# A change to a kernel

A Trainium2 kernel in raw Bass for eight cores. Each change is traced through the code before it is run; then its result is given, and at the end why.

## The inputs

From the reference program:

~~~python
kernel_name = 'mk_decoder_preln_d1_seqx_r8_8889a7'
~~~

The reference program's inputs, by name, type and shape, before any split over the cores:

~~~text
x: float32 [8, 256, 256]
ctx_2048: float32 [8, 1601, 256]
L0_attn_Wq: float32 [256, 2048]
L0_attn_Wk: float32 [256, 512]
L0_attn_Wv: float32 [256, 512]
L0_attn_Wo: float32 [2048, 256]
L0_xattn_q_w: float32 [256, 256]
L0_xattn_q_b: float32 [256]
L0_xattn_k_w: float32 [256, 256]
L0_xattn_k_b: float32 [256]
L0_xattn_v_w: float32 [256, 256]
L0_xattn_v_b: float32 [256]
L0_xattn_k_img_w: float32 [256, 256]
L0_xattn_k_img_b: float32 [256]
L0_xattn_v_img_w: float32 [256, 256]
L0_xattn_v_img_b: float32 [256]
L0_xattn_o_w: float32 [256, 256]
L0_xattn_o_b: float32 [256]
L0_xattn_norm_q_w: float32 [256]
L0_xattn_norm_k_w: float32 [256]
L0_xattn_norm_k_img_w: float32 [256]
L0_ffn_Wr: float32 [256, 8]
L0_ffn_Wg: float32 [8, 256, 256]
L0_ffn_Wu: float32 [8, 256, 256]
L0_ffn_Wd: float32 [8, 256, 256]
~~~

## The kernel

This version passes the check below. Parts that the changes do not touch are left out, as marked.

~~~python
import concourse.bass as bass
from concourse import mybir
from contextlib import ExitStack
F32 = mybir.dt.float32
BF16 = mybir.dt.bfloat16
F32R = mybir.dt.float32r
I32 = mybir.dt.int32
ALU = mybir.AluOpType
ACT = mybir.ActivationFunctionType
X_AXIS = mybir.AxisListType.X
P = 128
CORES, S, D = 8, 256, 256
NT = S // P
FT = D // P
LN_EPS, RMS_EPS = 1e-5, 1e-6
HQ, HKV, HD, WIN = 16, 4, 128, 64
NBLK = S // WIN
NSTEP = NBLK * 2
P_RING = 4
NH, XD = 16, 16
N_TXT, N_IMG = 1344, 257
NKEY = N_TXT + N_IMG
KT_TILES = -(-NKEY // P)
LAST = NKEY - (KT_TILES - 1) * P
MIX = N_TXT // P
HALF = N_TXT - MIX * P
NG = 4
HH = NH // 2
PHASES = [(0, 0), (1, 0), (0, 1), (1, 1)]
NPH = len(PHASES)
XSTEP = NPH * KT_TILES
PARTS = [(0, 0), (1, 0), (2, 0), (0, 1), (1, 1), (0, 2), (1, 2)]
QSLOT = [(0, 3), (3, 5), (5, 7)]
NPART = len(PARTS)
KROWS = XD * NPART
XROWS = KROWS + 2
MAXN = N_TXT // 3
MAX_CHUNKS = [(0, MAXN), (MAXN, MAXN), (2 * MAXN, MAXN), (N_TXT, N_IMG)]
NCHK = len(MAX_CHUNKS)
NO_SCORE = -3e38
XP_RING = 3
KW_RING = 3
CHUNKS = [(0, 2), (2, 4), (4, 6), (6, 8), (8, 10), (10, 11), (11, 13)]
NCH = len(CHUNKS)
NORM_BATCHES = [(0, 6), (6, 13)]
VW = XD + 1
E, F = 8, 256
W_RING = 4
W_RAW = 2
NEWTON = 3
def kinds_of(t):
    return [(0, 0, P)] if t < MIX else [(0, 0, HALF), (1, HALF, P)] if t == MIX else [(1, 0, key_count(t))]
def chunk_of(t):
    return next((j, t - t0) for j, (t0, t1) in enumerate(CHUNKS) if t0 <= t < t1)
def v_slots(t):
    return (t,) if t < MIX else (MIX, MIX + 1) if t == MIX else (t + 1,)
def key_count(t):
    return LAST if t == KT_TILES - 1 else P
def chunk_keys(j):
    return CHUNKS[j][0] * P, min(CHUNKS[j][1] * P, NKEY)
def key_kinds(j):
    k0, k1 = chunk_keys(j)
    return [(w, max(k0, a), min(k1, b)) for w, a, b in ((0, 0, N_TXT), (1, N_TXT, NKEY)) if max(k0, a) < min(k1, b)]
COPIED = [(0, 2, 3, 5, 6), (3,), (3,), (3,)]
COPIES = [(ph, h) for ph in range(NPH) for h in COPIED[ph]]
def maxima(ph):
    out, behind = [], []
    for h in range(HH):
        units = [("mx", ph, h, c) for c in range(NCHK)]
        out += units[:2] + behind + units[2:]
        behind = [("hm", ph, h)] if h in COPIED[ph] else []
    return out + behind
FRONT = [(("ak", 0), 0), (("ak", 1), 1), (("aq", 0), 1), (("aq", 1), 1), (("ak", 2), 1), (("ak", 3), 2), (("vt", 0), 1), (("vt", 1), 0),
         (("aq", 2), 1), (("aq", 3), 2), (("aq", 4), 1), (("kind",), 0), (("aq", 5), 1), (("aq", 6), 0), (("aq", 7), 0)]
class Context:
    def __init__(self):
        self.made, self.squared = 0, 0
        self.after = [(6, g) for g in ([("kr", 0)], [], [("sc", 0)], [("kt", 0), ("sc", 1), ("ks", 0)],
                                       [("kp", 0), ("kt", 1), ("sc", 2), ("ks", 1)], [("kp", 1), ("kt", 2), ("ks", 2)])]
        self.after += [(13, g) for g in ([("kr", 1), ("kp", 2)], [], [("sc", 3)], [("kt", 3), ("sc", 4)],
                                         [("ks", 3), ("kt", 4), ("sc", 5)], [("ks", 4), ("kt", 5), ("kp", 3), ("sc", 6)],
                                         [("ks", 5), ("kt", 6), ("kp", 4)], [("ks", 6), ("kp", 5)],
                                         [("kp", 6), ("krow",)] + [("kd", g) for g in range(NG)])]
    def product(self):
        t = self.made
        self.made += 1
        j, i = chunk_of(t)
        last = t + 1 == CHUNKS[j][1]
        return [("kv", t)] + self.squares(t) + ([("ct", j + 2)] if last and j + 2 < NCH else [])
    def squares(self, until):
        out = [("sq", t) for t in range(self.squared, until)]
        self.squared = until
        return out
    def next(self):
        if not self.after or self.after[0][0] > self.made:
            return []
        need, group = self.after.pop(0)
        return (self.squares(need) if self.squared < need else []) + group
def schedule():
    context = Context()
    ev = [("ln",), ("ct", 0)] + context.product() + [("xt",), ("ct", 1)]
    for e, keys in FRONT:
        for _ in range(keys):
            ev += context.product()
        ev += [e] + context.next()
    early = maxima(0)
    def some(n):
        return [early.pop(0) for _ in range(min(n, len(early)))]
    behind = {3: [("o", 0, 0), ("o", 0, 1)], 4: [("o", 0, 2), ("o", 0, 3), ("x1", 0)], 5: [("xa", 0), ("xT", 0)], 6: [("q", 0), ("qsq", 0)],
# ... lines 110 to 120 left out
    ev += [("o", 1, 0), ("o", 1, 1), ("v", NSTEP - 1), ("qx", 0, 0), ("qx", 0, 1)]
    ev += [("o", 1, 2), ("qx", 0, 2), ("qx", 0, 3)] + some(8) + [("o", 1, 3)] + some(4) + [("x1", 1)]
    ev += some(5) + [("xa", 1)] + some(2) + [("xT", 1)] + some(2) + [("q", 1), ("qsq", 1)]
    ev += some(len(early)) + [("mred", 0), ("mpost", 0), ("qr", 1), ("wd", 0), ("wd", 1), ("wrd",), ("xb", 0), ("xb", 1)]
    mid = {s: [] for s in range(XSTEP)}
    end = {s: [] for s in range(XSTEP + 1)}
    for ph in range(1, NPH):
        s0, s1 = max(0, KT_TILES * (ph - 1) - 3), KT_TILES * ph - 3
        units = maxima(ph)
        for i, e in enumerate(units):
            at, part = divmod(i * (s1 - s0) * 3 // len(units), 3)
            (mid if part == 0 else end)[s0 + at].append(e)
        end[s1 - 1] += [("mred", ph)]
        end[s1] += [("mpost", ph)]
    for at, steps in ((2, [("qx", 1, 0), ("qx", 1, 1)]), (4, [("qx", 1, 2), ("qx", 1, 3)])):
        end[at] += steps
    for ph in range(NPH - 1):
        mid[KT_TILES * (ph + 1) + 2] += [("otr", ph)]
    for at, steps in ((30, [("atr", 0)]), (32, [("oproj", 0)]), (33, [("ln3", 0)]), (35, [("cT", 0)])):
        end[at] += steps
    for e, at in ((0, 14), (1, 24), (2, 32), (3, 40)):
        end[at] += [("ws", e), ("wd", e + W_RAW)]
    end[45] += [("wr",)]
# ... lines 144 to 147 left out
        if s and s % KT_TILES == 0:
            ev += [("oev", s // KT_TILES - 1)]
        ev += end[s]
    ev += [("pv", XSTEP - 1), ("oev", NPH - 1), ("otr", NPH - 1), ("atr", 1), ("oproj", 1), ("ln3", 1), ("cT", 1)]
    for e in range(E + 1):
        if e < E:
            ev += [("gu", e)]
# ... lines 155 to 163 left out
                ev += [("wd", e - 1 + W_RING + W_RAW)]
    return ev
SCHEDULE = schedule()
MISC1 = dict.fromkeys(("ct", "kv", "kt", "xT", "q", "qx", "mx", "mpost"), (6, 7))
MISC3 = dict.fromkeys(("mx", "mpost", "xT", "q", "qx", "otr", "atr", "oproj", "cT"), (4, 5, 7))
BANKS = [MISC1 | dict.fromkeys(("xt", "ak", "aq", "vt", "v"), (4, 5)) | {"s": (0, 1), "t": (2, 3)},
         MISC1 | {"v": (4,), "o": (5,), "s": (0, 1), "t": (2, 3), "mx": (0, 1, 2, 3)},
         MISC3 | {"st": (0, 2), "gu": (0, 2), "router": (7,), "dn": (4, 5)}]
O_BANK = 6
def bank_uses():
    used, turn, place, stretch, before = [0] * 8, {}, {}, 0, None
# ... lines 175 to 187 left out
PLACE, USED_BEFORE = bank_uses()
def decoder_layer(nc, a, out):
    ctx = ExitStack()
    with ctx:
        def sb(name, shape, dt=F32, stack=ctx):
            return stack.enter_context(nc.sbuf_tensor(name, shape, dt))
        def sem(name):
            return ctx.enter_context(nc.semaphore(name))
        X = sb("X", [P, NT, D])
        ident = sb("ident", [P, P])
# ... lines 198 to 209 left out
        Vc = sb("Vc", [P, KT_TILES + 1, NH, VW])
        ks01_made = sb("ks01_made", [P, 4 * NKEY])
        ks23_wq = sb("ks23_wq", [P, 4 * NKEY])
        KS = [m[:, :].bitcast(BF16).rearrange("p (g h n) -> p g h n", g=2, h=4) for m in (ks01_made, ks23_wq)]
        QS = sb("QS", [P, NG, 4, S], BF16)
# ... lines 215 to 220 left out
        qparts = sb("qparts", [P, NT, NH, NPART, XD], BF16)
        sumsq_q = sb("sumsq_q", [P, NT])
        q_rstd = sb("q_rstd", [P, NT])
        xmax = sb("xmax", [P, NPH, HH, NCHK])
        mtop = sb("mtop", [P, 2, HH])
        mneg = sb("mneg", [P, 2 * HH])
        mT = sb("mT", [2 * HH, P], BF16)
        junk = sb("junk", [P, D])
        with ExitStack() as sa:
            XT = sb("XT", [P, FT, S], stack=sa)
# ... lines 231 to 237 left out
            XN = made[:, at[5]:at[5] + NT * D].rearrange("p (t n) -> p t n", t=NT)
# ... lines 239 to 243 left out
            VT = wv_vt[:, FT * HKV * HD:].rearrange("p (h n) -> p h n", h=HKV)
            kw = wv_vt[:, 0:KW_RING * FT * 2 * P].rearrange("p (r f n) -> p r f n", r=KW_RING, f=FT)
            wo = sb("wo", [P, HQ, D], stack=sa)
            QT = sb("QT", [P, NBLK, HQ, WIN], stack=sa)
            KT = sb("KT", [P, HKV, S], stack=sa)
            V = sb("V", [P, 3, HKV * HD], stack=sa)
            PA = sb("PA", [P, P_RING, 512], stack=sa)
            PT = sb("PT", [P, 2, 512], stack=sa)
            OT = sb("OT", [P, HQ, S], stack=sa)
# ... lines 253 to 263 left out
        with ExitStack() as sc:
            attnT = sb("attnT", [P, FT, S], stack=sc)
            XN3 = sb("XN3", [P, NT, D], stack=sc)
# ... lines 267 to 270 left out
            PX = sb("PX", [P, XP_RING, 2, 512], stack=sc)
            Osb = sb("Osb", [P, 2, S], stack=sc)
            copied = sb("copied", [P, 2, NCHK - 1, MAXN], BF16, stack=sc)
            attn = sb("attn", [P, NT, D], stack=sc)
            oinv = sb("oinv", [P, 2, 2, 4], stack=sc)
            otmp = sb("otmp", [P, 2, 2, 64], stack=sc)
# ... lines 277 to 289 left out
        psum = ctx.enter_context(nc.psum_tensor("psum", [P, 8, 512], F32))
# ... lines 291 to 312 left out
        copied_part, copied_max = sem("copied_part"), sem("copied_max")
        mneg_ready, m_rows = sem("mneg_ready"), sem("m_rows")
        pv_done, o_evac, attn_part = sem("pv_done"), sem("o_evac"), sem("attn_part")
# ... lines 316 to 318 left out
        c_xn, c_xhi, c_shift, c_exp = sem("c_xn"), sem("c_xhi"), sem("c_shift"), sem("c_exp")
# ... lines 320 to 322 left out
        def wait_full(eng, *e):
            b, n = PLACE[e]
            eng.wait_ge(bank_full[b], n + 1)
        def wait_read(eng, *e):
            b, n = PLACE[e]
            eng.wait_ge(bank_free[b], n + 1)
        def wait_all_read(eng, steps):
            last = {}
            for e in steps:
                b, n = PLACE[e]
                last[b] = max(last.get(b, 0), n + 1)
            for b, n in sorted(last.items()):
                eng.wait_ge(bank_free[b], n)
        def link_on(eng, semaphore):
            count = [0]
            def link(ins):
                count[0] += 1
                ins.then_inc(semaphore, 1)
                eng.wait_ge(semaphore, count[0])
            return link
        @block.sync
        def _(sp):
            def load_heads(w, n, h0, h1, done):
                sp.dma_start(w[:, :, h0 * HD:h1 * HD],
                             a[n][:, h0 * HD:h1 * HD].rearrange("(f p) n -> p f n", p=P)).then_inc(done, 16)
            def wt(name):
                return a[name].rearrange("(f p) n -> p f n", p=P)
            c_ = a["ctx"]
            def load_text(t0, t1, done):
                sp.dma_start(ctxk[:, t0:t1, :], c_[N_IMG + t0 * P:N_IMG + t1 * P, :].rearrange("(t p) d -> p t d", p=P)).then_inc(done, 16)
# ... lines 353 to 355 left out
            def load_kv(i, s):
                sp.dma_start(xkv_w[i][:, :, 0:D], wt(f"wT_k{s}")).then_inc(load_xkv[i], 16)
                sp.dma_start(xkv_w[i][:, :, D:2 * D], wt(f"wT_v{s}")).then_inc(load_xkv[i], 16)
                sp.dma_start(xkv_b[i][:, 0:D], a[f"L0_xattn_k{s}_b"].partition_broadcast(P)).then_inc(load_xkv[i], 16)
                sp.dma_start(xkv_b[i][:, D:2 * D], a[f"L0_xattn_v{s}_b"].partition_broadcast(P)).then_inc(load_xkv[i], 16)
# ... lines 361 to 386 left out
            for e in SCHEDULE:
                kind_, arg = e[0], e[1:]
                if kind_ == "krow":
                    sp.wait_ge(kind_cast, 1)
                    wait_all_read(sp, [("kv", t) for t in range(KT_TILES)])
                    wait_all_read(sp, [("ak", k) for k in range(2)])
                    sp.wait_ge(k_split, NCH)
                    for half in range(2):
                        sp.dma_start(KS[half][KROWS:XROWS, :, :, :].rearrange("p g h n -> p (g h) n"),
                                     kind.unsqueeze(1).to_broadcast([2, NH // 2, NKEY])).then_inc(kind_rows, 16)
                elif kind_ == "kd":
                    g = arg[0]
                    half, r = divmod(g, 2)
                    for i, (pk, _) in enumerate(PARTS):
                        sp.dma_start(KS[half][XD * i:XD * (i + 1), r, :, :], kp[64 * r:64 * r + 64, pk, half, :]).then_inc(ks_loaded[g], 16)
                elif kind_ == "mpost":
                    wait_read(sp, *e)
                    half, qt = PHASES[arg[0]]
                    sp.dma_start(QS[KROWS:XROWS, 2 * half:2 * half + 2, :, qt * P:(qt + 1) * P].rearrange("p g h n -> p (g h) n"),
                                 mT[:, :]).then_inc(m_rows, 16)
                elif kind_ == "wrd":
                    sp.dma_start(wr[:, :, :], a["L0_ffn_Wr"].rearrange("(f p) n -> p f n", p=P)).then_inc(load_r, 16)
                    sp.dma_start(tri[:, :, :], a["c_tri"]).then_inc(load_r, 16)
# ... lines 410 to 423 left out
        def _(pe):
            def product(dst, stationary, moving, first, last):
                for k, (s_, m_) in enumerate(((0, 0), (0, 1), (1, 0))):
                    mm = pe.matmul(dst, stationary(s_), moving(m_), start=first and k == 0, stop=last and k == 2)
                return mm
            def project(dst, w, head):
                for f in range(FT):
                    mm = pe.matmul(dst, w[:, f, head * HD:(head + 1) * HD], XT[:, f, :], start=(f == 0), stop=(f == FT - 1))
                return mm
            pe.wait_ge(load_ident, 16)
            OBv = bank[O_BANK].rearrange("p (k q) -> p k q", k=2)
            for e in SCHEDULE:
# ... lines 436 to 561 left out
                                       identb[:, :], start=True, stop=True)
                    mm.then_inc(done, 1)
                elif kind_ == "mx":
                    ph, h, c = arg
                    half, qt = PHASES[ph]
                    g = 2 * half + h // 4
                    if (h % 4, c) == (0, 0):
                        pe.wait_ge(ks_loaded[g], 16 * NPART)
                        wait_read(pe, "qx", qt, g)
                    k0, kn = MAX_CHUNKS[c]
                    pe.matmul(dst[:, 0:kn], QS[0:KROWS, g, h % 4, qt * P:(qt + 1) * P], KS[half][0:KROWS, h // 4, h % 4, k0:k0 + kn],
                              start=True, stop=True).then_inc(done, 1)
                elif kind_ == "mpost":
                    pe.wait_ge(mneg_ready, arg[0] + 1)
                    pe.transpose(dst[0:2 * HH, 0:P], mneg[:, :], ident[:, :]).then_inc(done, 1)
                elif kind_ == "st":
                    s = arg[0]
                    ph, t = divmod(s, KT_TILES)
                    half, qt = PHASES[ph]
                    kn = key_count(t)
                    if s < 2:
                        pe.wait_ge(bank_free[b + 1], USED_BEFORE[b + 1])
                    if s == 0:
                        pe.wait_ge(kind_rows, 32)
                    if t == 0:
                        pe.wait_ge(m_rows, 16 * (ph + 1))
                    for h in range(HH):
                        mm = pe.matmul(psum[0:kn, b + h // 4, (h % 4) * P:(h % 4 + 1) * P], KS[half][0:XROWS, h // 4, h % 4, t * P:t * P + kn],
                                       QS[0:XROWS, 2 * half + h // 4, h % 4, qt * P:(qt + 1) * P], start=True, stop=True)
                    mm.then_inc(done, 1)
                elif kind_ == "pv":
                    s = arg[0]
                    ph, t = divmod(s, KT_TILES)
                    half = PHASES[ph][0]
                    kn = key_count(t)
                    if s == 0:
                        pe.wait_ge(bank_free[O_BANK], USED_BEFORE[O_BANK])
                        wait_all_read(pe, [("kv", k) for k in range(KT_TILES)])
                    if t == 0 and ph:
                        pe.wait_ge(o_evac, ph)
                    wait_read(pe, "st", s)
                    for v in v_slots(t):
                        for h in range(HH):
                            gg, r = divmod(h, 4)
                            mm = pe.matmul(OBv[32 * r:32 * r + VW, v // (MIX + 1), gg * P:(gg + 1) * P], Vc[0:kn, v, HH * half + h, :],
                                           PX[0:kn, s % XP_RING, gg, r * P:(r + 1) * P],
                                           start=(v == 0 and gg == 0), stop=(v == KT_TILES and gg == 1), skip_group_check=True,
                                           tile_position=(0, 32 * r))
                    mm.then_inc(pv_done, 1)
                elif kind_ == "otr":
                    pe.wait_ge(o_evac, arg[0] + 1)
                    for kd in range(2):
                        for gg in range(2):
                            o = (2 * kd + gg) * P
                            mm = pe.transpose(dst[:, o:o + P], Osb[:, kd, gg * P:(gg + 1) * P], ident[:, :])
                    mm.then_inc(done, 1)
                elif kind_ == "atr":
                    u = arg[0]
                    pe.wait_ge(attn_part, 2 * (u + 1))
                    for f in range(FT):
                        mm = pe.transpose(dst[:, f * P:(f + 1) * P], attn[:, u, f * P:(f + 1) * P], ident[:, :])
                    mm.then_inc(done, 1)
                elif kind_ == "oproj":
                    u = arg[0]
                    pe.wait_ge(load_xo, 32)
                    wait_read(pe, "atr", u)
                    for f in range(FT):
                        mm = pe.matmul(dst[:, 0:D], attnT[:, f, u * P:(u + 1) * P], xo_w[:, f, :], start=(f == 0), stop=(f == FT - 1))
                    mm.then_inc(done, 1)
                elif kind_ == "cT":
                    u = arg[0]
                    pe.wait_ge(c_xn, u + 1)
                    for f in range(FT):
                        mm = pe.transpose(dst[:, f * P:(f + 1) * P], XN3[:, u, f * P:(f + 1) * P], ident[:, :])
                    mm.then_inc(done, 1)
# ... lines 637 to 643 left out
                elif kind_ == "gu":
                    ex = arg[0]
                    if ex == 0:
                        wait_all_read(pe, [("cT", u) for u in range(NT)])
                    pe.wait_ge(w_lo, ex + 1)
                    for j in range(2):
# ... lines 650 to 663 left out
        def _(act):
            act.wait_ge(sums_cleared, 2)
            for e in SCHEDULE:
# ... lines 667 to 727 left out
                elif kind_ == "xT":
                    u = arg[0]
                    wait_full(act, *e)
                    act.activation(xT[:, :, u * P:(u + 1) * P], src[:, 0:D].rearrange("p (f n) -> p f n", f=FT), ACT.Copy).then_inc(done, 1)
                elif kind_ == "qsq":
                    u = arg[0]
                    wait_read(act, "q", u)
                    if u == 0:
                        act.wait_ge(sq_done, KT_TILES)
                    else:
                        act.wait_ge(qsq_done, u)
                    act.activation(junk[:, :], qraw[:, u, :], ACT.Square, accum_out=sumsq_q[:, u:u + 1]).then_inc(qsq_done, 1)
                elif kind_ == "qr":
                    u = arg[0]
                    for i, (s0, s1) in enumerate(QSLOT):
                        act.wait_ge(q_parts, 3 * u + i + 1)
                        act.activation(qparts[:, u, :, s0 + 1:s1, :],
                                       qparts[:, u, :, s0:s0 + 1, :].to_broadcast([P, NH, s1 - s0 - 1, XD]), ACT.Copy).then_inc(q_copied, 1)
                elif kind_ == "qx":
                    u, g = arg
                    wait_full(act, *e)
                    act.activation(QS[0:KROWS, g, :, u * P:(u + 1) * P], src[0:KROWS, :].rearrange("p (h n) -> p h n", h=4),
                                   ACT.Copy).then_inc(done, 1)
                elif kind_ == "mx" and arg[:2] in COPIES and arg[2] < NCHK - 1:
                    i = COPIES.index(arg[:2])
                    wait_full(act, *e)
                    if i >= 2:
                        act.wait_ge(copied_max, i - 1)
                    act.activation(copied[:, i % 2, arg[2], :], src[:, 0:MAXN], ACT.Copy).then_inc(done, 1)
                elif kind_ == "st":
                    s = arg[0]
                    kn = key_count(s % KT_TILES)
                    wait_full(act, *e)
                    if s >= XP_RING:
                        act.wait_ge(pv_done, s - XP_RING + 1)
                    act.activation(PX[0:kn, s % XP_RING, :, :], psum[0:kn, b:b + 2, :], ACT.Exp, scale=float(XD) ** -0.5).then_inc(done, 1)
                elif kind_ == "oev":
                    g = arg[0]
                    act.wait_ge(pv_done, KT_TILES * (g + 1))
                    if g:
                        wait_full(act, "otr", g - 1)
                    act.activation(Osb[:, :, :], bank[O_BANK].rearrange("p (k q) -> p k q", k=2), ACT.Copy).then_inc(o_evac, 1)
                elif kind_ == "atr":
                    wait_full(act, *e)
                    act.activation(attnT[:, :, arg[0] * P:(arg[0] + 1) * P], src[:, 0:D].rearrange("p (f n) -> p f n", f=FT), ACT.Copy).then_inc(done, 1)
                elif kind_ == "wr":
                    act.wait_ge(load_r, 32)
                    act.activation(wrp[:, 0, :, :], wr[:, :, :], ACT.Copy).then_inc(wr_split, 1)
                elif kind_ == "ws" and arg[0] >= W_RING:
                    ex = arg[0]
# ... lines 778 to 797 left out
        def _(dve):
# ... lines 799 to 816 left out
            def layer_norm(tiles, dst):
                t0, t1 = tiles[0], tiles[-1] + 1
                for t in tiles:
                    ins = dve.bn_stats(stats[:, t, :], X[:, t, :])
                link(ins)
                for t in tiles:
                    ins = dve.bn_aggr(meanvar[:, t, :], stats[:, t, :])
                link(ins)
                inverse_root(meanvar[:, t0:t1, 1], 1.0, LN_EPS, len(tiles), rstd[:, t0:t1])
                for t in tiles:
                    ins = dve.tensor_scalar(dst[:, t, :], X[:, t, :], meanvar[:, t, 0:1], rstd[:, t:t + 1], ALU.subtract, ALU.mult)
                return ins
# ... lines 829 to 831 left out
            for e in SCHEDULE:
# ... lines 833 to 915 left out
                elif kind_ == "q":
                    u = arg[0]
                    wait_full(dve, *e)
                    dve.tensor_tensor(qraw[:, u, :], src[:, 0:D], xq_b[:, :], ALU.add).then_inc(done, 1)
                elif kind_ == "qr":
                    u = arg[0]
# ... lines 922 to 933 left out
                    dve.wait_ge(q_parts, 3 * u + 2)
                    dve.tensor_tensor(part[2], res, part[1], ALU.subtract).then_inc(q_parts, 1)
                elif kind_ == "mx":
                    ph, h, c = arg
                    if (ph, h) in COPIES and c < NCHK - 1:
                        continue
                    wait_full(dve, *e)
                    dve.tensor_reduce(xmax[:, ph, h, c:c + 1], src[:, 0:MAX_CHUNKS[c][1]], X_AXIS, ALU.max).then_inc(done, 1)
                elif kind_ == "hm":
                    wait_all_read(dve, [("mx",) + arg + (c,) for c in range(NCHK - 1)])
                    text = copied[:, COPIES.index(arg) % 2, :, :].rearrange("p c n -> p (c n)")
                    dve.tensor_scalar(text, text, NO_SCORE, NO_SCORE, ALU.max, ALU.max, accum_out=xmax[:, arg[0], arg[1], 0:1]).then_inc(copied_max, 1)
                elif kind_ == "mred":
                    ph = arg[0]
                    copies = sum(p <= ph for p, _ in COPIES)
                    dve.wait_ge(copied_max, copies)
                    wait_all_read(dve, [u for u in maxima(ph) if u[0] == "mx"])
                    dve.tensor_reduce(mtop[:, 0, :], xmax[:, ph, :, 0:NCHK - 1], X_AXIS, ALU.max)
                    link(dve.tensor_copy(mtop[:, 1, :], xmax[:, ph, :, NCHK - 1]))
                    dve.tensor_scalar(mneg[:, :], mtop[:, :, :].rearrange("p k h -> p (k h)"), -1.0, None, ALU.mult).then_inc(mneg_ready, 1)
                elif kind_ == "mpost":
                    ph = arg[0]
                    wait_full(dve, *e)
                    if ph:
                        dve.wait_ge(m_rows, 16 * ph)
                    dve.tensor_copy(mT[:, :], src[0:2 * HH, 0:P]).then_inc(done, 1)
                elif kind_ == "otr":
                    half, qt = PHASES[arg[0]]
                    wait_full(dve, *e)
                    ov = src.rearrange("p (k g h d) -> p k g h d", k=2, g=2, h=4)
                    link(dve.reciprocal(oinv[:, :, :, :], ov[:, :, :, :, XD]))
                    for kd in range(2):
                        ins = dve.tensor_tensor(otmp[:, kd, :, :].rearrange("p g (h d) -> p g h d", h=4), ov[:, kd, :, :, 0:XD],
                                                oinv[:, kd, :, :].unsqueeze(3).to_broadcast([P, 2, 4, XD]), ALU.mult)
                    ins.then_inc(done, 1)
                    wait_read(dve, *e)
                    dve.tensor_tensor(attn[:, qt, P * half:P * (half + 1)], otmp[:, 0, :, :].rearrange("p g n -> p (g n)"),
                                      otmp[:, 1, :, :].rearrange("p g n -> p (g n)"), ALU.add).then_inc(attn_part, 1)
                elif kind_ == "oproj":
                    u = arg[0]
                    wait_full(dve, *e)
                    dve.wait_ge(x_biased, u + 1)
                    dve.tensor_tensor(X[:, u, :], X[:, u, :], src[:, 0:D], ALU.add).then_inc(done, 1)
                elif kind_ == "ln3":
                    wait_read(dve, "oproj", arg[0])
                    layer_norm([arg[0]], XN3).then_inc(c_xn, 1)
                elif kind_ == "cT":
                    u = arg[0]
                    dve.wait_ge(c_xhi, u + 1)
                    dve.tensor_tensor(XT3[:, 1, :, u * P:(u + 1) * P], src[:, 0:D].rearrange("p (f n) -> p f n", f=FT),
                                      XT3[:, 0, :, u * P:(u + 1) * P].bitcast(F32), ALU.subtract).then_inc(done, 1)
                elif kind_ == "router":
                    wait_full(dve, *e)
                    lv = src[:, 0:NT * E].rearrange("p (t e) -> p t e", e=E)
                    link(dve.tensor_reduce(top[:, :], lv, X_AXIS, ALU.max))
                    dve.tensor_tensor(logit[:, :, :], lv, top[:, :].unsqueeze(2).to_broadcast([P, NT, E]), ALU.subtract).then_inc(c_shift, 1)
                elif kind_ == "gates":
                    dve.wait_ge(c_exp, 1)
# ... lines 992 to 1027 left out
            def inverse_root(src, scale, eps, y):
                n = y.shape[1]
                v, t = (k[:, 0:n] for k in pool_newton)
                link(pool.tensor_scalar(v, src, scale, eps, ALU.mult, ALU.add))
                link(pool.tensor_tensor(y, v, minus_half[:, 0:n], ALU.pow))
                link(pool.tensor_tensor(t, y, y, ALU.mult))
                link(pool.tensor_tensor(t, t, v, ALU.mult))
                link(pool.tensor_scalar(t, t, -0.5, 1.5, ALU.mult, ALU.add))
                return pool.tensor_tensor(y, y, t, ALU.mult)
# ... lines 1037 to 1083 left out
def kernel(**inputs):
# ... lines 1085 to 1087 left out
    def constants():
        r = _np.arange(P)[:, None] % WIN
        k = _np.arange(P)[None, :]
        own = (k < WIN) & (k <= r)
        std = (k >= r + 1) & (k <= r + WIN)
        swap = ((k < WIN) & (k <= r)) | ((k >= WIN) & (k - WIN >= r + 1))
        mask = _np.stack([_np.where(m, 0.0, -1e30) for m in (own, std, swap)], 1).astype(_np.float32)
        tri = _np.broadcast_to(_np.tril(_np.ones((E, E), _np.float32), -1), (P, E, E))
        kinds = _np.zeros((2, NKEY), _np.float32)
        kinds[0, :N_TXT] = 1.0
        kinds[1, N_TXT:] = 1.0
        return {"c_ident": _np.eye(P, dtype=_np.float32), "c_mask": mask, "c_tri": _np.ascontiguousarray(tri), "c_kind": kinds}
# ... lines 1100 to 1113 left out
    aps = {n[3:]: nc.dram_tensor(n, v.shape, mybir.dt.from_np(v.dtype), kind="ExternalInput").ap() for n, v in in_maps[0].items()}
    out = nc.dram_tensor("out_x", (S, D), F32, kind="ExternalOutput").ap()
# ... lines 1116 to 1119 left out
~~~

## The check

Each version is built for the chip and then run in the instruction-level simulator with its race detector on. The run must end, and the outputs must be finite and agree with the reference within bounds. A version can fail by a data race, a semaphore race, a deadlock, NaN or inf, wrong values, a read of memory that it has not written, or a refusal by the build. The simulator fills memory that was never written with NaN and refuses most reads of bytes that still belong to an earlier tile.

## Change 1, to the kernel above

~~~diff
--- before.py
+++ after.py
@@ -25,9 +25,8 @@
 MIX = N_TXT // P
 HALF = N_TXT - MIX * P
 NG = 4
-HH = NH // 2
-PHASES = [(0, 0), (1, 0), (0, 1), (1, 1)]
-NPH = len(PHASES)
+GH = NH // NG
+NPH = NG
 XSTEP = NPH * KT_TILES
 PARTS = [(0, 0), (1, 0), (2, 0), (0, 1), (1, 1), (0, 2), (1, 2)]
 QSLOT = [(0, 3), (3, 5), (5, 7)]
@@ -61,14 +60,13 @@
 def key_kinds(j):
     k0, k1 = chunk_keys(j)
     return [(w, max(k0, a), min(k1, b)) for w, a, b in ((0, 0, N_TXT), (1, N_TXT, NKEY)) if max(k0, a) < min(k1, b)]
-COPIED = [(0, 2, 3, 5, 6), (3,), (3,), (3,)]
-COPIES = [(ph, h) for ph in range(NPH) for h in COPIED[ph]]
-def maxima(ph):
+COPIED = {(0, 0): (0, 2), (1, 0): (0, 2), (0, 1): (0, 2), (2, 0): (3,), (3, 0): (3,)}
+def maxima(g, u):
     out, behind = [], []
-    for h in range(HH):
-        units = [("mx", ph, h, c) for c in range(NCHK)]
+    for h in range(GH):
+        units = [("mx", g, u, h, c) for c in range(NCHK)]
         out += units[:2] + behind + units[2:]
-        behind = [("hm", ph, h)] if h in COPIED[ph] else []
+        behind = [("hm", g, u, h)] if h in COPIED.get((g, u), ()) else []
     return out + behind
 FRONT = [(("ak", 0), 0), (("ak", 1), 1), (("aq", 0), 1), (("aq", 1), 1), (("ak", 2), 1), (("ak", 3), 2), (("vt", 0), 1), (("vt", 1), 0),
          (("aq", 2), 1), (("aq", 3), 2), (("aq", 4), 1), (("kind",), 0), (("aq", 5), 1), (("aq", 6), 0), (("aq", 7), 0)]
@@ -103,7 +101,7 @@
         for _ in range(keys):
             ev += context.product()
         ev += [e] + context.next()
-    early = maxima(0)
+    early = maxima(0, 0) + maxima(1, 0)
     def some(n):
         return [early.pop(0) for _ in range(min(n, len(early)))]
     behind = {3: [("o", 0, 0), ("o", 0, 1)], 4: [("o", 0, 2), ("o", 0, 3), ("x1", 0)], 5: [("xa", 0), ("xT", 0)], 6: [("q", 0), ("qsq", 0)],
@@ -121,23 +119,21 @@
     ev += [("o", 1, 0), ("o", 1, 1), ("v", NSTEP - 1), ("qx", 0, 0), ("qx", 0, 1)]
     ev += [("o", 1, 2), ("qx", 0, 2), ("qx", 0, 3)] + some(8) + [("o", 1, 3)] + some(4) + [("x1", 1)]
     ev += some(5) + [("xa", 1)] + some(2) + [("xT", 1)] + some(2) + [("q", 1), ("qsq", 1)]
-    ev += some(len(early)) + [("mred", 0), ("mpost", 0), ("qr", 1), ("wd", 0), ("wd", 1), ("wrd",), ("xb", 0), ("xb", 1)]
+    ev += some(6) + [("qr", 1)] + some(4) + [("qx", 1, 0)] + maxima(0, 1)
+    ev += [("mred", 0), ("mpost", 0), ("qx", 1, 1), ("wd", 0), ("wd", 1), ("wrd",), ("xb", 0), ("xb", 1)]
     mid = {s: [] for s in range(XSTEP)}
     end = {s: [] for s in range(XSTEP + 1)}
     for ph in range(1, NPH):
         s0, s1 = max(0, KT_TILES * (ph - 1) - 3), KT_TILES * ph - 3
-        units = maxima(ph)
+        units = early + maxima(1, 1) if ph == 1 else maxima(ph, 0) + maxima(ph, 1)
         for i, e in enumerate(units):
             at, part = divmod(i * (s1 - s0) * 3 // len(units), 3)
             (mid if part == 0 else end)[s0 + at].append(e)
         end[s1 - 1] += [("mred", ph)]
         end[s1] += [("mpost", ph)]
-    for at, steps in ((2, [("qx", 1, 0), ("qx", 1, 1)]), (4, [("qx", 1, 2), ("qx", 1, 3)])):
-        end[at] += steps
+    end[2] += [("qx", 1, 2), ("qx", 1, 3)]
     for ph in range(NPH - 1):
         mid[KT_TILES * (ph + 1) + 2] += [("otr", ph)]
-    for at, steps in ((30, [("atr", 0)]), (32, [("oproj", 0)]), (33, [("ln3", 0)]), (35, [("cT", 0)])):
-        end[at] += steps
     for e, at in ((0, 14), (1, 24), (2, 32), (3, 40)):
         end[at] += [("ws", e), ("wd", e + W_RAW)]
     end[45] += [("wr",)]
@@ -148,7 +144,8 @@
         if s and s % KT_TILES == 0:
             ev += [("oev", s // KT_TILES - 1)]
         ev += end[s]
-    ev += [("pv", XSTEP - 1), ("oev", NPH - 1), ("otr", NPH - 1), ("atr", 1), ("oproj", 1), ("ln3", 1), ("cT", 1)]
+    ev += [("pv", XSTEP - 1), ("oev", NPH - 1), ("otr", NPH - 1), ("atr", 0), ("atr", 1), ("oproj", 0), ("oproj", 1), ("ln3",),
+           ("cT", 0), ("cT", 1)]
     for e in range(E + 1):
         if e < E:
             ev += [("gu", e)]
@@ -164,6 +161,7 @@
                 ev += [("wd", e - 1 + W_RING + W_RAW)]
     return ev
 SCHEDULE = schedule()
+COPIES = [e[1:] for e in SCHEDULE if e[0] == "hm"]
 MISC1 = dict.fromkeys(("ct", "kv", "kt", "xT", "q", "qx", "mx", "mpost"), (6, 7))
 MISC3 = dict.fromkeys(("mx", "mpost", "xT", "q", "qx", "otr", "atr", "oproj", "cT"), (4, 5, 7))
 BANKS = [MISC1 | dict.fromkeys(("xt", "ak", "aq", "vt", "v"), (4, 5)) | {"s": (0, 1), "t": (2, 3)},
@@ -221,10 +219,10 @@
         qparts = sb("qparts", [P, NT, NH, NPART, XD], BF16)
         sumsq_q = sb("sumsq_q", [P, NT])
         q_rstd = sb("q_rstd", [P, NT])
-        xmax = sb("xmax", [P, NPH, HH, NCHK])
-        mtop = sb("mtop", [P, 2, HH])
-        mneg = sb("mneg", [P, 2 * HH])
-        mT = sb("mT", [2 * HH, P], BF16)
+        xmax = sb("xmax", [P, NPH, GH, NT, NCHK])
+        mtop = sb("mtop", [P, 2, GH, NT])
+        mneg = sb("mneg", [P, 2 * GH * NT])
+        mT = sb("mT", [2 * GH * NT, P], BF16)
         junk = sb("junk", [P, D])
         with ExitStack() as sa:
             XT = sb("XT", [P, FT, S], stack=sa)
@@ -401,9 +399,7 @@
                         sp.dma_start(KS[half][XD * i:XD * (i + 1), r, :, :], kp[64 * r:64 * r + 64, pk, half, :]).then_inc(ks_loaded[g], 16)
                 elif kind_ == "mpost":
                     wait_read(sp, *e)
-                    half, qt = PHASES[arg[0]]
-                    sp.dma_start(QS[KROWS:XROWS, 2 * half:2 * half + 2, :, qt * P:(qt + 1) * P].rearrange("p g h n -> p (g h) n"),
-                                 mT[:, :]).then_inc(m_rows, 16)
+                    sp.dma_start(QS[KROWS:XROWS, arg[0], :, :], mT[:, :]).then_inc(m_rows, 16)
                 elif kind_ == "wrd":
                     sp.dma_start(wr[:, :, :], a["L0_ffn_Wr"].rearrange("(f p) n -> p f n", p=P)).then_inc(load_r, 16)
                     sp.dma_start(tri[:, :, :], a["c_tri"]).then_inc(load_r, 16)
@@ -562,62 +558,58 @@
                                        identb[:, :], start=True, stop=True)
                     mm.then_inc(done, 1)
                 elif kind_ == "mx":
-                    ph, h, c = arg
-                    half, qt = PHASES[ph]
-                    g = 2 * half + h // 4
-                    if (h % 4, c) == (0, 0):
+                    g, u, h, c = arg
+                    if (h, c) == (0, 0):
                         pe.wait_ge(ks_loaded[g], 16 * NPART)
-                        wait_read(pe, "qx", qt, g)
+                        wait_read(pe, "qx", u, g)
                     k0, kn = MAX_CHUNKS[c]
-                    pe.matmul(dst[:, 0:kn], QS[0:KROWS, g, h % 4, qt * P:(qt + 1) * P], KS[half][0:KROWS, h // 4, h % 4, k0:k0 + kn],
+                    pe.matmul(dst[:, 0:kn], QS[0:KROWS, g, h, u * P:(u + 1) * P], KS[g // 2][0:KROWS, g % 2, h, k0:k0 + kn],
                               start=True, stop=True).then_inc(done, 1)
                 elif kind_ == "mpost":
                     pe.wait_ge(mneg_ready, arg[0] + 1)
-                    pe.transpose(dst[0:2 * HH, 0:P], mneg[:, :], ident[:, :]).then_inc(done, 1)
+                    pe.transpose(dst[0:2 * GH * NT, 0:P], mneg[:, :], ident[:, :]).then_inc(done, 1)
                 elif kind_ == "st":
                     s = arg[0]
-                    ph, t = divmod(s, KT_TILES)
-                    half, qt = PHASES[ph]
+                    g, t = divmod(s, KT_TILES)
                     kn = key_count(t)
                     if s < 2:
                         pe.wait_ge(bank_free[b + 1], USED_BEFORE[b + 1])
                     if s == 0:
                         pe.wait_ge(kind_rows, 32)
                     if t == 0:
-                        pe.wait_ge(m_rows, 16 * (ph + 1))
-                    for h in range(HH):
-                        mm = pe.matmul(psum[0:kn, b + h // 4, (h % 4) * P:(h % 4 + 1) * P], KS[half][0:XROWS, h // 4, h % 4, t * P:t * P + kn],
-                                       QS[0:XROWS, 2 * half + h // 4, h % 4, qt * P:(qt + 1) * P], start=True, stop=True)
+                        pe.wait_ge(m_rows, 16 * (g + 1))
+                    for h in range(GH):
+                        mm = pe.matmul(psum[0:kn, b + h // 2, (h % 2) * S:(h % 2 + 1) * S], KS[g // 2][0:XROWS, g % 2, h, t * P:t * P + kn],
+                                       QS[0:XROWS, g, h, :], start=True, stop=True)
                     mm.then_inc(done, 1)
                 elif kind_ == "pv":
                     s = arg[0]
-                    ph, t = divmod(s, KT_TILES)
-                    half = PHASES[ph][0]
+                    g, t = divmod(s, KT_TILES)
                     kn = key_count(t)
                     if s == 0:
                         pe.wait_ge(bank_free[O_BANK], USED_BEFORE[O_BANK])
                         wait_all_read(pe, [("kv", k) for k in range(KT_TILES)])
-                    if t == 0 and ph:
-                        pe.wait_ge(o_evac, ph)
+                    if t == 0 and g:
+                        pe.wait_ge(o_evac, g)
                     wait_read(pe, "st", s)
                     for v in v_slots(t):
-                        for h in range(HH):
-                            gg, r = divmod(h, 4)
-                            mm = pe.matmul(OBv[32 * r:32 * r + VW, v // (MIX + 1), gg * P:(gg + 1) * P], Vc[0:kn, v, HH * half + h, :],
-                                           PX[0:kn, s % XP_RING, gg, r * P:(r + 1) * P],
-                                           start=(v == 0 and gg == 0), stop=(v == KT_TILES and gg == 1), skip_group_check=True,
-                                           tile_position=(0, 32 * r))
+                        for h in range(GH):
+                            mm = pe.matmul(OBv[32 * h:32 * h + VW, v // (MIX + 1), :], Vc[0:kn, v, GH * g + h, :],
+                                           PX[0:kn, s % XP_RING, h // 2, (h % 2) * S:(h % 2 + 1) * S],
+                                           start=(v == 0), stop=(v == KT_TILES), skip_group_check=True,
+                                           tile_position=(0, 32 * h))
                     mm.then_inc(pv_done, 1)
                 elif kind_ == "otr":
                     pe.wait_ge(o_evac, arg[0] + 1)
                     for kd in range(2):
-                        for gg in range(2):
-                            o = (2 * kd + gg) * P
-                            mm = pe.transpose(dst[:, o:o + P], Osb[:, kd, gg * P:(gg + 1) * P], ident[:, :])
+                        for u in range(NT):
+                            o = (2 * kd + u) * P
+                            mm = pe.transpose(dst[:, o:o + P], Osb[:, kd, u * P:(u + 1) * P], ident[:, :])
                     mm.then_inc(done, 1)
                 elif kind_ == "atr":
                     u = arg[0]
-                    pe.wait_ge(attn_part, 2 * (u + 1))
+                    if u == 0:
+                        pe.wait_ge(attn_part, NG)
                     for f in range(FT):
                         mm = pe.transpose(dst[:, f * P:(f + 1) * P], attn[:, u, f * P:(f + 1) * P], ident[:, :])
                     mm.then_inc(done, 1)
@@ -630,7 +622,7 @@
                     mm.then_inc(done, 1)
                 elif kind_ == "cT":
                     u = arg[0]
-                    pe.wait_ge(c_xn, u + 1)
+                    pe.wait_ge(c_xn, 1)
                     for f in range(FT):
                         mm = pe.transpose(dst[:, f * P:(f + 1) * P], XN3[:, u, f * P:(f + 1) * P], ident[:, :])
                     mm.then_inc(done, 1)
@@ -748,12 +740,12 @@
                     wait_full(act, *e)
                     act.activation(QS[0:KROWS, g, :, u * P:(u + 1) * P], src[0:KROWS, :].rearrange("p (h n) -> p h n", h=4),
                                    ACT.Copy).then_inc(done, 1)
-                elif kind_ == "mx" and arg[:2] in COPIES and arg[2] < NCHK - 1:
-                    i = COPIES.index(arg[:2])
+                elif kind_ == "mx" and arg[:3] in COPIES and arg[3] < NCHK - 1:
+                    i = COPIES.index(arg[:3])
                     wait_full(act, *e)
                     if i >= 2:
                         act.wait_ge(copied_max, i - 1)
-                    act.activation(copied[:, i % 2, arg[2], :], src[:, 0:MAXN], ACT.Copy).then_inc(done, 1)
+                    act.activation(copied[:, i % 2, arg[3], :], src[:, 0:MAXN], ACT.Copy).then_inc(done, 1)
                 elif kind_ == "st":
                     s = arg[0]
                     kn = key_count(s % KT_TILES)
@@ -934,49 +926,50 @@
                     dve.wait_ge(q_parts, 3 * u + 2)
                     dve.tensor_tensor(part[2], res, part[1], ALU.subtract).then_inc(q_parts, 1)
                 elif kind_ == "mx":
-                    ph, h, c = arg
-                    if (ph, h) in COPIES and c < NCHK - 1:
+                    g, u, h, c = arg
+                    if (g, u, h) in COPIES and c < NCHK - 1:
                         continue
                     wait_full(dve, *e)
-                    dve.tensor_reduce(xmax[:, ph, h, c:c + 1], src[:, 0:MAX_CHUNKS[c][1]], X_AXIS, ALU.max).then_inc(done, 1)
+                    dve.tensor_reduce(xmax[:, g, h, u, c:c + 1], src[:, 0:MAX_CHUNKS[c][1]], X_AXIS, ALU.max).then_inc(done, 1)
                 elif kind_ == "hm":
                     wait_all_read(dve, [("mx",) + arg + (c,) for c in range(NCHK - 1)])
                     text = copied[:, COPIES.index(arg) % 2, :, :].rearrange("p c n -> p (c n)")
-                    dve.tensor_scalar(text, text, NO_SCORE, NO_SCORE, ALU.max, ALU.max, accum_out=xmax[:, arg[0], arg[1], 0:1]).then_inc(copied_max, 1)
+                    dve.tensor_scalar(text, text, NO_SCORE, NO_SCORE, ALU.max, ALU.max, accum_out=xmax[:, arg[0], arg[2], arg[1], 0:1]).then_inc(copied_max, 1)
                 elif kind_ == "mred":
-                    ph = arg[0]
-                    copies = sum(p <= ph for p, _ in COPIES)
-                    dve.wait_ge(copied_max, copies)
-                    wait_all_read(dve, [u for u in maxima(ph) if u[0] == "mx"])
-                    dve.tensor_reduce(mtop[:, 0, :], xmax[:, ph, :, 0:NCHK - 1], X_AXIS, ALU.max)
-                    link(dve.tensor_copy(mtop[:, 1, :], xmax[:, ph, :, NCHK - 1]))
-                    dve.tensor_scalar(mneg[:, :], mtop[:, :, :].rearrange("p k h -> p (k h)"), -1.0, None, ALU.mult).then_inc(mneg_ready, 1)
+                    g = arg[0]
+                    copies = [i + 1 for i, c in enumerate(COPIES) if c[0] == g]
+                    if copies:
+                        dve.wait_ge(copied_max, copies[-1])
+                    wait_all_read(dve, [e for u in range(NT) for e in maxima(g, u) if e[0] == "mx"])
+                    dve.tensor_reduce(mtop[:, 0, :, :], xmax[:, g, :, :, 0:NCHK - 1], X_AXIS, ALU.max)
+                    link(dve.tensor_copy(mtop[:, 1, :, :], xmax[:, g, :, :, NCHK - 1]))
+                    dve.tensor_scalar(mneg[:, :], mtop[:, :, :, :].rearrange("p k h u -> p (k h u)"), -1.0, None, ALU.mult).then_inc(mneg_ready, 1)
                 elif kind_ == "mpost":
                     ph = arg[0]
                     wait_full(dve, *e)
                     if ph:
                         dve.wait_ge(m_rows, 16 * ph)
-                    dve.tensor_copy(mT[:, :], src[0:2 * HH, 0:P]).then_inc(done, 1)
+                    dve.tensor_copy(mT[:, :], src[0:2 * GH * NT, 0:P]).then_inc(done, 1)
                 elif kind_ == "otr":
-                    half, qt = PHASES[arg[0]]
                     wait_full(dve, *e)
-                    ov = src.rearrange("p (k g h d) -> p k g h d", k=2, g=2, h=4)
+                    ov = src.rearrange("p (k u h d) -> p k u h d", k=2, u=NT, h=GH)
                     link(dve.reciprocal(oinv[:, :, :, :], ov[:, :, :, :, XD]))
                     for kd in range(2):
-                        ins = dve.tensor_tensor(otmp[:, kd, :, :].rearrange("p g (h d) -> p g h d", h=4), ov[:, kd, :, :, 0:XD],
-                                                oinv[:, kd, :, :].unsqueeze(3).to_broadcast([P, 2, 4, XD]), ALU.mult)
+                        ins = dve.tensor_tensor(otmp[:, kd, :, :].rearrange("p u (h d) -> p u h d", h=GH), ov[:, kd, :, :, 0:XD],
+                                                oinv[:, kd, :, :].unsqueeze(3).to_broadcast([P, NT, GH, XD]), ALU.mult)
                     ins.then_inc(done, 1)
                     wait_read(dve, *e)
-                    dve.tensor_tensor(attn[:, qt, P * half:P * (half + 1)], otmp[:, 0, :, :].rearrange("p g n -> p (g n)"),
-                                      otmp[:, 1, :, :].rearrange("p g n -> p (g n)"), ALU.add).then_inc(attn_part, 1)
+                    dve.tensor_tensor(attn[:, :, GH * XD * arg[0]:GH * XD * (arg[0] + 1)], otmp[:, 0, :, :], otmp[:, 1, :, :],
+                                      ALU.add).then_inc(attn_part, 1)
                 elif kind_ == "oproj":
                     u = arg[0]
                     wait_full(dve, *e)
                     dve.wait_ge(x_biased, u + 1)
                     dve.tensor_tensor(X[:, u, :], X[:, u, :], src[:, 0:D], ALU.add).then_inc(done, 1)
                 elif kind_ == "ln3":
-                    wait_read(dve, "oproj", arg[0])
-                    layer_norm([arg[0]], XN3).then_inc(c_xn, 1)
+                    for u in range(NT):
+                        wait_read(dve, "oproj", u)
+                    layer_norm([0, 1], XN3).then_inc(c_xn, 1)
                 elif kind_ == "cT":
                     u = arg[0]
                     dve.wait_ge(c_xhi, u + 1)
~~~

### Trace

1. Hunks in order.
- Constants: `HH`, `PHASES` go; `GH = 4`, `NPH = NG = 4`; KT_TILES = ceil(1601/128) = 13, so XSTEP stays 52.
- `COPIED` becomes a dict by (g, u); `maxima(g, u)` gives mx events of four indices.
- Schedule: `early = maxima(0, 0) + maxima(1, 0)`; `some(6)`, `qr`, `some(4)`, `qx 1 0`, `maxima(0, 1)`, then `mred 0`; leftovers go to phase 1; the tail (atr, oproj, ln3, cT) moves to the end.
- `COPIES` is now derived from the order of hm events in SCHEDULE.
- `xmax`, `mtop` reshaped; `mneg`, `mT` keep their shapes, with the sizes written in `GH` and `NT`.
- sync: m rows go to QS rows 112:114 of group g.
- PE: mx, mpost, st, pv, otr index by group; atr, cT still index by `u`, with new waits; PSUM pair b, b+1 and bank 6.
- ACT: copies keyed by `arg[:3]`, semaphore `copied_max`, buffer `copied`.
- DVE: mx, hm, mred, mpost, otr, ln3.

2. Maxima rows. `mneg` is flattened as k, h, u, so mT row = 8k + 2h + u, 16 rows of 128. The destination QS[112:114, g, :, :] is 2 x 4 x 256, walked as k, h, query, and query = 128u + n. Both sides hold 2048 bf16 elements in the same order. The matmul reads of mx use rows 0:112 only, so the row DMA touches other partitions. DVE waits `m_rows` >= 16*ph before it rewrites mT, which covers the earlier DMA.

3. Score step. For h = 0..3 the target is bank b + h//2, columns (h%2)*256 to +256; h = 3 ends at column 512 of b+1. Each output is 256 fp32 = 1 KiB, inside one bank. ACT reads the pair into PX[.., 0:2, 512], and pv reads PX[.., h//2, (h%2)*256..]; the two layouts agree.

4. pv in bank 6. Head h writes partitions 32h to 32h+16 with columns k*256 to +256. Does `start=(v == 0)` on every head destroy another head's sums? The Trainium skill's PSUM page bounds the cleared region by bank and written 32-partition quadrant, and each head has its own quadrant. The image half (v = 11, `start` false) meets clear bits at group start and overwrites; for v = 12, 13 it adds. Each group again starts with v = 0 on each quadrant, after `o_evac` >= g. The sums are sound.

5. otr. Transposes put (kd, u) at column (2kd+u)*128, with head h at 32h. DVE views this as k=2, u=2, h=4, d=32; reciprocal takes d = 16, the denominator. `attn[:, :, 64g:64g+64]` is [P, 2, 64], like `otmp[:, 0, :, :]`. Four otr events raise `attn_part` to 4 = NG, which atr 0 awaits; atr 1 follows it on PE. `c_xn` now gets one increment, and both cT waits ask for 1.

6. Count the maxima stream. `maxima(0, 0)` with h in (0, 2) copied: h0 4 events, h1 2 + hm + 2 = 5, h2 4, h3 5, total 18. `maxima(1, 0)` is likewise 18, so early holds 36. The printed calls consume 8 + 4 + 5 + 2 + 2 = 21, then 6 + 4 = 31. Could a left-out line before them consume some? PE would meet an mx ahead of `("qx", 0, 0)`, which is first emitted in the printed line just before, and would wait on a qx placed later; the passing version had the same calls, and could not have passed that way. So 31 are consumed and 31 - 18 = 13 of `maxima(1, 0)`: h0 (4), h1 with hm(1,0,0) (5), h2 (4). The stop is directly after mx(1,0,2,3). Left in early: mx(1,0,3,0), mx(1,0,3,1), hm(1,0,2), mx(1,0,3,2), mx(1,0,3,3).

7. Order of hm in SCHEDULE. First hm(0,0,0), hm(0,0,2), hm(1,0,0). Then `[("qx", 1, 0)] + maxima(0, 1)` emits hm(0,1,0), hm(0,1,2). Only in phase 1 filling does hm(1,0,2) appear. `COPIES` is therefore (0,0,0)=0, (0,0,2)=1, (1,0,0)=2, (0,1,0)=3, (0,1,2)=4, (1,0,2)=5, and so on.

8. Does the order of ACT's copies match those indices? ACT follows the mx events: (0,0,0), (0,0,2), (1,0,0), then (1,0,2), then (0,1,0), (0,1,2). The copy order is 0, 1, 2, 5, 3, 4. The guard is `if i >= 2: act.wait_ge(copied_max, i - 1)`:
- i = 2: wait >= 1, met by hm(0,0,0).
- (1,0,2): i = 5, wait >= 4.

`copied_max` is incremented only by the hm branch on DVE, in order. hm(0,0,0), hm(0,0,2) and hm(1,0,0) can finish, since ACT has already copied their chunks: value 3. The fourth increment is hm(0,1,0), which first executes `wait_all_read(dve, [("mx",) + arg + (c,) ...])` for mx(0,1,0,0..2). Those chunks are copied by ACT, whose `then_inc(done, 1)` is behind the blocked wait in ACT's own in-order stream; DVE skips them with `continue`.

9. Can anything break this circle? A wait met through a bank count is by total on that bank: mx(0,1,0,c) has a later use number than mx(1,0,2,c') wherever they share a bank, and its read signal is issued only by ACT. ACT stands at `wait_ge(copied_max, 4)` for mx(1,0,2,0) with the value at 3. PE can fill that bank but cannot reuse it. DVE sits no later than hm(0,1,0). No other printed engine raises `copied_max`. The bank assignment in bank_uses is left out, but the circle does not depend on which bank is chosen.

10. Remaining places. `mred 0` takes `copies[-1]` = 5 (indices 0, 1, 3, 4), never reached. Later groups 2 and 3 have one copied head each, in order. Before the stall, every mx with g = 0 or 1, u = 0 finds qx(0,0) and qx(0,1) already emitted, and the first copies use slots 0, 1, 0 with proper guards, so no race precedes the stall. The new operand shapes match on each printed instruction.

11. Weighing. The arithmetic of groups, accumulation bits and rows holds up. The copy numbering does not: ACT's copy for (1,0,2) awaits an increment that needs ACT's own later copies. It occurs on every timing. The forecast is a hang in the attention maxima, before the first cross-attention scores.

Verdict before the run: it deadlocks (chance of passing: 4 in 100).

### Result

The version deadlocked.

~~~text
DeadlockException: Deadlock detected!
simulate(): machine quiescent with 21 timeline(s) still parked — deadlock:
  core 0 I-124: parked on SemWait { wait: SyncWait { sync_type: semaphore, id: 115, ant_name: Some("bank_free7"), wait_mode: sem_ge_imm, wait_value: Some(18), wait_reg: None }, receive_overhead_ns: 0 }
  core 0 I-2100: parked on SemWait { wait: SyncWait { sync_type: semaphore, id: 165, ant_name: Some("copied_max"), wait_mode: sem_ge_imm, wait_value: Some(4), wait_reg: None }, receive_overhead_ns: 8 }
  core 0 I-2683: parked on SemWait { wait: SyncWait { sync_type: semaphore, id: 103, ant_name: Some("bank_full3"), wait_mode: sem_ge_imm, wait_value: Some(12), wait_reg: None }, receive_overhead_ns: 7 }
  core 0 I-3193: parked on SemWait { wait: SyncWait { sync_type: semaphore, id: 171, ant_name: Some("load_w0"), wait_mode: sem_ge_imm, wait_value: Some(48), wait_reg: None }, receive_overhead_ns: 35 }
[cut]
~~~

## Trying a fix

Steps 7 to 9 found it: I-2100 waits for `copied_max` at 4, the `i - 1` of (1, 0, 2). The other parked waits fit; the list is cut. The repair must emit `hm(1,0,2)` before `maxima(0, 1)`; renumbering `COPIES` alone would let slot 1 be overwritten.

~~~diff
--- before.py
+++ after.py
@@ -120,5 +120,5 @@
     ev += [("o", 1, 2), ("qx", 0, 2), ("qx", 0, 3)] + some(8) + [("o", 1, 3)] + some(4) + [("x1", 1)]
     ev += some(5) + [("xa", 1)] + some(2) + [("xT", 1)] + some(2) + [("q", 1), ("qsq", 1)]
-    ev += some(6) + [("qr", 1)] + some(4) + [("qx", 1, 0)] + maxima(0, 1)
+    ev += some(6) + [("qr", 1)] + some(7) + [("qx", 1, 0)] + maxima(0, 1)
     ev += [("mred", 0), ("mpost", 0), ("qx", 1, 1), ("wd", 0), ("wd", 1), ("wrd",), ("xb", 0), ("xb", 1)]
     mid = {s: [] for s in range(XSTEP)}
~~~

The three further events end with `hm(1,0,2)`, so copies and `hm` events share one order: (1,0,2) is index 3 and waits for 2, (0,1,0) waits for 3, (0,1,2) waits for 4. `mred` 0 then asks for 6, all earlier. Two maxima of head 3 stay for phase 1. Bank turns shift, but `PLACE` follows the schedule. The remaining risk is a fault behind the stall in left-out lines, which seems small. Chance of passing: 88 in 100.

The patched version passed the check.

The run confirms that the stall is gone and that it hid no second fault the check sees; the patched version was not run on a chip. The patch cures the fault and keeps every copied head. "The repair must emit `hm(1,0,2)` before `maxima(0, 1)`" is too strong: dropping `some(4)` would also align both orders by the code. Three events move ahead of `mred 0`; `COPIES` still follows `hm` order.

## Why change 1 failed

`COPIES` numbers the heads by their `hm` order, and the guard makes copy `i` wait for the first `i - 1` reductions. So the copies of heads 0 to `i - 2` must come before the copy of head `i` on ACT's stream; keeping copies and `hm` events in one order ensures that. Here the copy with index 5 came before the one with index 3. A wait that only later work on the same in-order stream can satisfy never ends, as the Trainium skill's page "Debugging Trainium Hangs" describes for unsatisfiable waits. Before the change each `maxima(ph)` finished before the next began, so heads were copied and reduced in one order. An `hm` could follow the first two copies of the next head, as for heads 2 and 3 of phase 0, but those copies waited only for earlier reductions. A chip would hang too (not run).

The trace in hindsight. The forecast was right. Step 8 decided it, with the cut counted in step 6 and the `hm` order in step 7; these hold on a recount. Step 6 reasoned about left-out schedule lines through the `qx` wait, and step 9 left bank_uses unseen. The printed wait value agrees with i = 5, so it bears out a cut after the first copy of (1,0,2) and before `hm(1,0,2)`, though not the exact count of 31. Steps 2 to 5 on rows, score columns, accumulation and transposes concern lines that stay in the patched version, which passed.

To carry over. When a change splits or interleaves event lists that feed a small ring, write out the order of the producers and the order of the releases separately, and check that each slot index and wait value fits both.
